# A change to a kernel

A Trainium2 kernel in raw Bass. Each change is traced through the code before it is run; then its result is given, and at the end why.

## The kernel

This version passes the check below. Parts that the changes do not touch are left out, as marked.

~~~python
from contextlib import ExitStack
import numpy as np
import concourse.bass as bass
from concourse import mybir
F32 = mybir.dt.float32
F16 = mybir.dt.float16
I32 = mybir.dt.int32
ACT = mybir.ActivationFunctionType
ALU = mybir.AluOpType
P = 128
H_SCALE = 2.0 ** 8
W_SCALE = 2.0 ** 7
G_SCALE = H_SCALE * W_SCALE
X_SCALE = 2.0 ** 4
WX_SCALE = G_SCALE / X_SCALE
# ... lines 16 to 24 stand in the diff
                  bias_columns, bias_rows, turned_wih, turned_whh, turned_lin, bl, rgcn_w, out):
    N, C = x.shape
    E = src.shape[0]
    T = E // N
    NR = rgcn_w.shape[0]
    K = N // P
    G = 4 * C
    HN = N // 2
    XS = len(BY_ONEHOT)
    DEEP = 5
    SLOTS = DEEP * K
# ... lines 36 to 40 left out
    def picked_nodes(e):
        return slice(0, HN if BY_ONEHOT[e] == HALF else N)
    def rows_count(turn, k):
        return sum(k in gathered_tiles(t) for u, (_, t) in enumerate(fetched[:turn + 1]) if u % DEEP == turn % DEEP)
    TILES = E // P
    NM = 12
    GR = NM // 2
# ... lines 48 to 58 left out
    AHEAD = 4
# ... lines 60 to 64 left out
    with ExitStack() as ctx:
        early, recurrent_only = ctx.enter_context(ExitStack()), ctx.enter_context(ExitStack())
        def sb_early(name, shape, dt):
            return early.enter_context(nc.sbuf_tensor(name, shape, dt))
        def sb_recurrent(name, shape, dt):
            return recurrent_only.enter_context(nc.sbuf_tensor(name, shape, dt))
        def sb(name, shape, dt):
            return ctx.enter_context(nc.sbuf_tensor(name, shape, dt))
        def sem(name):
            return ctx.enter_context(nc.semaphore(name))
        def pair(name):
            return [sem(f"{name}_{h}") for h in range(2)]
        gates = ctx.enter_context(nc.psum_tensor("gates", [P, 2, 2, 2 * HN], F32))
        work = ctx.enter_context(nc.psum_tensor("work", [P, 4, 512], F32))
# ... lines 79 to 85 stand in the diff
        sum_bank = [work[:, b, 0:HN] for b in (3, 2)]
        turned_bank = [work[:, b, 0:HN] for b in (1, 0)]
        whhT = [sb_early(f"whhT{l}", [P, G], F32) for l in range(2)]
# ... lines 89 to 96 stand in the diff
        msg_hi = sb("msg_hi", [P, AHEAD, GR, C], F16)
        wih_hi = [sb_recurrent(f"wih_hi{l}", [P, G], F16) for l in (1, 0)][::-1]
        wih_lo = [sb_recurrent(f"wih_lo{l}", [P, G], F16) for l in range(2)]
        src_onehot = sb_recurrent("src_onehot", [P, XS, K, N], F16)
        x_hi = sb_recurrent("x_hi", [P, K, C], F16)
        x_lo = sb_recurrent("x_lo", [P, K, C], F16)
        xg_hi = sb_recurrent("xg_hi", [P, 2, N], F16)
        xg_lo = sb_recurrent("xg_lo", [P, 2, N], F16)
# ... lines 105 to 114 left out
        edge_rows = sb("edge_rows", [P, 2, NG, C], F32)
        msg_full = sb("msg_full", [P, 2, GR, C], F32)
        table2_sb = sb("table2_sb", [P, K, NR * C], F32)
        picked = sb("picked", [P, 2, NPE * P], F16)
        x2 = sb("x2", [P, K, C], F32)
        yT = sb("yT", [P, N], F32)
# ... lines 121 to 127 stand in the diff
        bl2_col = sb("bl2_col", [P, 1], F32)
        bl2_rows = sb("bl2_rows", [P, C], F32)
        rgcn_sb = sb("rgcn_sb", [P, NR, C], F32)
        src_steps = sb("src_steps", [P, T, K], I32)
# ... lines 132 to 138 left out
        code_tiles = sb("code_tiles", [PT, P], F16)
        dst_edges = sb("dst_edges", [P, TILES], I32)
        norm_edges = sb("norm_edges", [P, TILES], F32)
# ... lines 142 to 148 stand in the diff
        block_iota_i = sb("block_iota_i", [P, K], I32)
        block_iota = sb("block_iota", [P, K], F32)
        xT = sb("xT", [P, N], F32)
        xT_biased = sb("xT_biased", [P, N], F32)
        rgcn_centred = sb("rgcn_centred", [P, NR * C], F32)
        wihT = [sb(f"wihT{l}", [P, G], F32) for l in range(2)]
        whh_hi = [sb(f"whh_hi{l}", [P, G], F16) for l in range(2)]
        whh_lo = [sb(f"whh_lo{l}", [P, G], F16) for l in range(2)]
# ... lines 157 to 162 stand in the diff
        h1T = sb("h1T", [P, N], F32)
        stats = sb("stats", [P, K, 6], F32)
# ... lines 165 to 178 left out
        bias_loaded = sem("bias_loaded")
        src_loaded = sem("src_loaded")
# ... lines 181 to 190 left out
        ident_ready = sem("ident_ready")
        eps_ready = sem("eps_ready")
        iota_ready = sem("iota_ready")
        edge_ready = sem("edge_ready")
# ... lines 195 to 204 stand in the diff
        wih_lo_ready = sem("wih_lo_ready")
        x_turned = sem("x_turned")
        x_gathered = [sem(f"x_gathered_{part}") for part in ("hi", "lo")]
        xg_hi_ready = sem("xg_hi_ready")
        xg_lo_ready = sem("xg_lo_ready")
# ... lines 210 to 214 left out
        table_taken = pair("table_taken")
        table_stored = sem("table_stored")
        rows_in = [sem(f"rows_in{s}") for s in range(SLOTS)]
        gates0 = pair("gates0")
        gates1 = pair("gates1")
        if_ready = pair("if_ready")
        g_ready = pair("g_ready")
        o_ready = pair("o_ready")
# ... lines 223 to 252 left out
        edge_rows_in = [[sem(f"edge_rows_in{b}_{n}") for n in range(NG)] for b in range(2)]
# ... lines 254 to 279 left out
        product_bank = [gate_bank[0], gate_bank[1], work[:, 0, :], work[:, 2, :], work[:, 3, :], gate_bank[2]]
        def product_banks(c):
            return product_bank if c + 1 < BLOCKS else [*product_bank[:3], gate_bank[2]]
        def relation(c, n, r):
            return product_banks(c)[n][:, r * C:(r + 1) * C]
# ... lines 285 to 290 stand in the diff
            return l * T + t + 1
        def store_half(engine, h):
            engine.wait_ge(result_ready, 2 * (h + 1))
            engine.dma_start(out[h * HN:(h + 1) * HN, :].rearrange("(k p) c -> p k c", p=P),
                             result[:, 2 * h:2 * (h + 1), :]).then_inc(result_stored, 16)
        block = ctx.enter_context(nc.Block())
# ... lines 297 to 308 stand in the diff
                store_chunk(0, k)
            sp.dma_start(lin_in[:, :, :], turned_lin).then_inc(lin_loaded, 16)
            sp.dma_start(wihT[1][:, :], turned_wih[1]).then_inc(wih_loaded[1], 16)
            sp.dma_start(whhT[1][:, :], turned_whh[1]).then_inc(whh_loaded[1], 16)
            sp.dma_start(bl1_col[:, :], bl[0].rearrange("(p a) -> p a", a=1)).then_inc(bl_loaded, 16)
            sp.dma_start(bl2_col[:, :], bl[1].rearrange("(p a) -> p a", a=1)).then_inc(bl_loaded, 16)
            sp.dma_start(bl2_rows[:, :], bl[1].partition_broadcast(P)).then_inc(bl_loaded, 16)
            sp.dma_start(rgcn_sb[:, :, :], rgcn_w.rearrange("r i o -> i r o")).then_inc(rgcn_loaded, 16)
            sp.dma_start(src_tiles[:, :], src[0:PT * P].rearrange("(t p) -> t p", p=P)).then_inc(edges_loaded, 16)
            for buf, a in ((rel_picked, rel_cols[:, 0:PT]), (src_edges, src_cols[:, PT:]), (rel_edges, rel_cols[:, PT:]),
                           (dst_edges, dst_cols), (norm_edges, norm_cols)):
                sp.dma_start(buf[:, :], a).then_inc(edges_loaded, 16)
            sp.wait_ge(code_computed, 1)
            sp.dma_start(code_table, code_tiles[:, :]).then_inc(code_stored, 16)
            sp.wait_ge(code_stored, 16)
            for c in range(BLOCKS):
                sp.wait_ge(h_full_ready[0], T // 4 + 2 * c)
# ... lines 326 to 330 left out
            for k in range(K):
                sp.wait_ge(msg_taken[k % 2], k // 2 + 1)
                sp.dma_start(msg_table[k * P:(k + 1) * P, :], table2_sb[:, k, :]).then_inc(msg_stored, 16)
            store_half(sp, 0)
            sp.wait_ge(result_stored, 32)
        @block.gpsimd
        def _(pool):
            pool.memset(ident[:, :], 0.0).then_inc(ident_ready, 1)
            pool.wait_ge(ident_ready, 1)
            pool.affine_select(out=ident[:, :], in_=ident[:, :], compare_op=ALU.not_equal, fill=1.0, base=0,
                               pattern=[[-1, P]], channel_multiplier=1).then_inc(ident_ready, 1)
            pool.iota(node_iota_i[:, :], pattern=[[1, N]], base=0, channel_multiplier=0).then_inc(iota_ready, 1)
            pool.iota(block_iota_i[:, :], pattern=[[P, K]], base=0, channel_multiplier=1).then_inc(iota_ready, 1)
            pool.wait_ge(iota_ready, 2)
# ... lines 345 to 354 stand in the diff
                    pool.indirect_dma_start(
                        rows[:, j * K + k, :], None, gate_table[l],
                        bass.IndirectOffsetOnAxis(src_steps[:, t, k:k + 1], axis=0)
                        ).then_inc(rows_in[j * K + k], 16)
# ... lines 359 to 369 left out
        def _(act):
# ... lines 371 to 374 left out
            def high_of_wih(l):
                act.wait_ge(wih_loaded[l], 16)
                act.activation(wih_hi[l][:, :], wihT[l][:, :], ACT.Copy, scale=WX_SCALE).then_inc(wih_hi_ready, 1)
            def high_of_x(half, nodes):
# ... lines 379 to 404 stand in the diff
            def high_of_h(h, counted):
                act.wait_ge(h_full_ready[h], counted)
                act.activation(h_hi[:, h, :], h_full[:, h, :], ACT.Copy).then_inc(h_hi_ready[h], 1)
            def gates_i_f(h, counted):
                act.wait_ge(gates0[h], counted)
                act.activation(act_if[:, h, :], gates[:, h, 0, :], ACT.Sigmoid, scale=1 / G_SCALE).then_inc(if_ready[h], 1)
            def biased_i_f(l, h, counted, wanted):
                act.wait_ge(gates0[h], counted)
                for gate in wanted:
                    ins = act.activation(act_if[:, h, gate * HN:(gate + 1) * HN], gates[:, h, 0, gate * HN:(gate + 1) * HN],
                                         ACT.Sigmoid, scale=1 / G_SCALE, bias=bias_cols[:, l, gate:gate + 1])
                ins.then_inc(if_ready[h], 1)
# ... lines 417 to 420 left out
            def gate_o(h, bias):
                act.activation(act_o[:, h, :], gates[:, h, 1, HN:], ACT.Sigmoid, scale=1 / G_SCALE, bias=bias
                               ).then_inc(o_ready[h], 1)
            act.wait_ge(cols_ready, 1)
            for l in range(2):
                for t in range(T):
                    now = l * T + t + 1
                    bias_g, bias_o = ([bias_cols[:, l, gate:gate + 1] if picked_half(t, h) else 0.0 for h in range(2)]
# ... lines 429 to 438 stand in the diff
                            act.activation(linT[:, a, :], lin_in[:, a, :], ACT.Copy, scale=scale).then_inc(lin_ready, 1)
                    if l == 0 and t == DIRECT[2]:
                        high_of_wih(1)
                    if l == 1 and t == DIRECT[1]:
                        act.activation(rgcn_hi[:, :], rgcn_sb[:, :, :].rearrange("p r c -> p (r c)"), ACT.Copy,
                                       scale=W_SCALE).then_inc(rgcn_hi_ready, 1)
# ... lines 445 to 450 left out
                    gate_g(0, now, bias_g[0])
                    gate_o(0, bias_o[0])
# ... lines 453 to 459 stand in the diff
                        gate_o(1, bias_o[1])
                    else:
                        i_f(1)
                        gate_g(1, now, bias_g[1])
                        tanh_of_cell(0, now)
                        gate_o(1, bias_o[1])
# ... lines 466 to 471 stand in the diff
                                   bias=bl1_col[:, :]).then_inc(h1T_ready, 1)
                if l == 0:
# ... lines 474 to 476 left out
                    for h in range(2):
                        act.wait_ge(x_turned, h + 1)
# ... lines 479 to 485 stand in the diff
            act.wait_ge(tanh_ready[1], 2 * T)
            act.wait_ge(turned_sum_done, 1)
            act.activation(yT[:, 0:HN], turned_bank[0], ACT.Copy).then_inc(yT_ready[0], 1)
# ... lines 489 to 515 left out
            for k, c, first, end in groups():
# ... lines 517 to 519 left out
                for m, (by_pe, n) in enumerate(tiles):
                    if first > 0 and m == GR // 2 and c + 1 < BLOCKS:
                        take_picked(c + 1)
                    if by_pe:
                        act.wait_ge(multiplied, PE_FIRST[c] + n + 1)
                        act.activation(msg_full[:, k % 2, m, :], relation(c, n, 0), ACT.Copy,
                                       scale=pick_scale[:, 0, edge_column(c, first + m)]).then_inc(first_relation, 1)
                    else:
                        act.wait_ge(edge_rows_in[c % 2][n], 16 * slot_fills(c, n))
                        act.activation(msg_full[:, k % 2, m, :], edge_rows[:, c % 2, n, :], ACT.Copy,
                                       scale=norm_edges[:, edge_column(c, first + m)]).then_inc(rows_taken, 1)
# ... lines 531 to 537 left out
                act.activation(msg_hi[:, k % AHEAD, 0:end - first, :], msg_full[:, k % 2, 0:end - first, :], ACT.Copy).then_inc(msg_hi_ready, 1)
# ... lines 539 to 547 left out
        def _(dve):
            def high_of_whh(l):
                dve.wait_ge(whh_loaded[l], 16)
                dve.tensor_scalar(whh_hi[l][:, :], whhT[l][:, :], W_SCALE, None,
                                  op0=ALU.mult).then_inc(whh_hi_ready, 1)
            def low_of_wih(l):
                dve.wait_ge(wih_hi_ready, l + 1)
                dve.scalar_tensor_tensor(wih_lo[l][:, :], wihT[l][:, :], WX_SCALE, wih_hi[l][:, :],
                                         op0=ALU.mult, op1=ALU.subtract).then_inc(wih_lo_ready, 1)
            def low_of_x(half, nodes, counted):
                dve.wait_ge(x_hi_ready, counted)
                dve.scalar_tensor_tensor(x_lo[:, half, :].rearrange("p k c -> p (k c)"), nodes, X_SCALE,
                                         x_hi[:, half, :].rearrange("p k c -> p (k c)"),
                                         op0=ALU.mult, op1=ALU.subtract).then_inc(x_lo_ready, 1)
            def low_of_whh(l):
                dve.wait_ge(whh_hi_ready, l + 1)
# ... lines 564 to 578 stand in the diff
                dve.tensor_copy(bias_parts[0:2, l, :], bias_in[:, l, :]).then_inc(bias_ready, 1)
            def low_of_bias(l):
                dve.wait_ge(bias_ready, 2 * l + 1)
                dve.tensor_tensor(bias_parts[LO:LO + 2, l, :], bias_in[:, l, :], bias_parts[0:2, l, :],
                                  ALU.subtract).then_inc(bias_ready, 1)
# ... lines 584 to 596 stand in the diff
            dve.tensor_tensor(bias_cols[:, :, :], bias_in_cols[:, :, 0, :], bias_in_cols[:, :, 1, :], ALU.add
                              ).then_inc(cols_ready, 1)
            low_of_wih(0)
            low_of_x(slice(0, K), x_nodes[:, :, :].rearrange("p k c -> p (k c)"), 1)
            def table_part(l, k):
# ... lines 602 to 610 stand in the diff
                base, tiles = PE_FIRST[PICK_BLOCKS[region]], PE_FIRST[PICK_BLOCKS[region + 1]] - PE_FIRST[PICK_BLOCKS[region]]
                first, end = (q * tiles // PICK_PIECES[region] for q in (piece, piece + 1))
                dve.tensor_scalar(pick_onehot[region][:, b, first * P:end * P], code[:, (base + first) * P:(base + end) * P],
                                  block_iota[:, b:b + 1], None, op0=ALU.is_equal).then_inc(pick_onehot_ready, 1)
            def centre_weights():
                dve.wait_ge(mean_ready, 1)
                dve.tensor_tensor(rgcn_centred[:, :], rgcn_sb[:, :, :].rearrange("p r c -> p (r c)"),
                                  work[:, 0, 0:NR * C], ALU.subtract).then_inc(centred_ready, 1)
            def new_h(h, counted):
                dve.wait_ge(tanh_ready[h], counted)
                dve.scalar_tensor_tensor(h_full[:, h, :], act_o[:, h, :], H_SCALE, tanh_c[:, h, :],
                                         op0=ALU.mult, op1=ALU.mult).then_inc(h_full_ready[h], 1)
# ... lines 623 to 626 left out
            def first_cell(h):
                dve.wait_ge(g_ready[h], l * T + 1)
                dve.tensor_tensor(cell[:, h, :], act_if[:, h, 0:HN], act_g[:, h, :], ALU.mult).then_inc(c_ready[h], 1)
# ... lines 630 to 633 left out
            def products(h, now):
                dve.wait_ge(if_ready[h], now)
# ... lines 636 to 643 left out
            def before_steps(l):
                if l == 1:
                    centre_weights()
                    for h in range(2):
# ... lines 648 to 654 stand in the diff
            def beside_first_layer(t):
                if t == 4:
                    dve.tensor_copy(node_iota[:, :], node_iota_i[:, :])
                elif t == 5:
# ... lines 659 to 662 left out
                elif t == 7:
                    dve.scalar_tensor_tensor(msg_index[:, :], src_edges[:, :], float(NR), rel_edges[:, :],
                                             op0=ALU.mult, op1=ALU.add).then_inc(edge_ready, 1)
                elif t == 10:
                    high_of_bias(1)
# ... lines 668 to 678 stand in the diff
                    dve.tensor_scalar(xT_biased[:, :], xT[:, :], bl2_col[:, :], None, op0=ALU.add
                                      ).then_inc(residual_ready, 1)
                elif 19 <= t < 19 + K:
# ... lines 682 to 691 left out
                elif 24 <= t < 24 + NR:
                    dve.wait_ge(scales_ready, 1)
                    dve.scalar_tensor_tensor(pick_scale[:, t - 24, :], rel_picked[:, :], float(t - 24), norm_scaled[:, :],
                                             op0=ALU.is_equal, op1=ALU.mult).then_inc(scales_ready, 1)
            for l in range(2):
# ... lines 697 to 705 stand in the diff
                for t in range(1, T):
                    now, step = l * T + t + 1, l * (T - 1) + t
                    spare = [s for s in range(DIRECT[1] + 6, T) if s not in DIRECT]
                    if l == 1 and t in spare[:K * PICK_PIECES[1]]:
                        build_pick(1, spare.index(t))
# ... lines 711 to 720 stand in the diff
                            dve.wait_ge(rgcn_hi_ready, 1)
                            dve.scalar_tensor_tensor(rgcn_lo[:, :], rgcn_sb[:, :, :].rearrange("p r c -> p (r c)"), W_SCALE,
                                                     rgcn_hi[:, :], op0=ALU.mult, op1=ALU.subtract).then_inc(rgcn_lo_ready, 1)
# ... lines 724 to 732 left out
            def link(ins):
                steps[0] += 1
                ins.then_inc(ln, 1)
# ... lines 736 to 748 left out
            def normalise(dest, ready):
                for k in range(K):
                    dve.tensor_scalar(dest[:, k, :], summed(k), mean_var[:, k, 0:1], rstd[:, k:k + 1],
                                      op0=ALU.subtract, op1=ALU.mult).then_inc(ready, 1)
# ... lines 753 to 757 left out
            dve.tensor_tensor(yT[:, HN:], turned_bank[1], xT_biased[:, HN:], ALU.add).then_inc(yT_ready[1], 1)
            deviation(0)
            normalise(x2, x2_ready)
            def take_table(k):
                dve.wait_ge(msg_projected, k + 1)
                dve.tensor_scalar(table2_sb[:, k, :], gate_bank[k][:, 0:NR * C], rstd[:, k:k + 1], None,
                                  op0=ALU.mult).then_inc(msg_taken[1], 1)
# ... lines 765 to 773 left out
            def build_dst(k, c, first, end, wanted=slice(None)):
                if k >= AHEAD:
                    dve.wait_ge(msg_free, k - AHEAD + 1)
                for m in range(first, end)[wanted]:
                    dve.tensor_scalar(dst_onehot[k % AHEAD * GR + m - first], node_iota[:, :], dst_f[:, edge_column(c, m)], None,
                                      op0=ALU.is_equal).then_inc(onehot_ready, 1)
# ... lines 780 to 790 left out
            for k, c, first, end in groups():
# ... lines 792 to 802 left out
                dve.tensor_tensor(msg_lo[:, k % AHEAD, 0:end - first, :], msg_full[:, k % 2, 0:end - first, :],
                                  msg_hi[:, k % AHEAD, 0:end - first, :], ALU.subtract).then_inc(msg_lo_ready, 1)
# ... lines 805 to 812 left out
        def _(pe):
# ... lines 814 to 816 left out
            def project(l, inT, k, first=False, last=False):
                return pe.matmul(table_bank[l][k], inT[:, k * P:(k + 1) * P], wihT[l][:, :], start=first, stop=last,
                                 skip_group_check=True)
            def keep_warm(bank, n):
                for _ in range(n):
                    pe.matmul(bank, zeros16[:, 0:P], zeros16[:, :], start=True, stop=True)
# ... lines 823 to 829 stand in the diff
                        mm = pe.matmul(x_part_bank(l, e, part)[:, picked_nodes(e)], x_part[:, k, :], src_onehot[:, e, k, picked_nodes(e)], start=(k == 0),
                                       stop=(k == K - 1), skip_group_check=True)
                    mm.then_inc(x_gathered[part], 1)
            def gathered_part(l, e, h, b, last=False):
                for q, gate in enumerate(BANKS[b]):
                    for n, (w, x_part) in enumerate(((wih_hi, xg_hi), (wih_lo, xg_hi), (wih_hi, xg_lo))):
                        mm = pe.matmul(gates[:, h, b, q * HN:(q + 1) * HN], w[l][:, gate * P:(gate + 1) * P],
                                       x_part[:, e % 2, h * HN:(h + 1) * HN], start=(q == 0 and n == 0),
# ... lines 838 to 882 stand in the diff
                hi, lo = whh_hi[l], whh_lo[l]
                def input_part(h, b):
                    for q, gate in enumerate(BANKS[b]):
                        for k in range(2):
                            pe.matmul(gates[:, h, b, q * HN + k * P:q * HN + (k + 1) * P],
                                      rows[:, j * K + 2 * h + k, gate * P:(gate + 1) * P], ident[:, :], is_transpose=True,
                                      start=(q == 0 and k == 0), stop=False, skip_group_check=True)
                def products(h, b, weights, state, last=False):
                    for q, gate in enumerate(BANKS[b]):
                        for w in weights:
                            mm = pe.matmul(gates[:, h, b, q * HN:(q + 1) * HN], w[:, gate * P:(gate + 1) * P],
                                           state[:, h, :], start=False, stop=last and q == 1,
                                           skip_group_check=True)
                    return mm
                def recurrent(h, split):
                    pe.wait_ge(h_hi_ready[h], split)
                    products(h, 0, (hi, lo), h_hi)
                    pe.wait_ge(h_lo_ready[h], split)
# ... lines 901 to 931 stand in the diff
                    for h in range(2):
                        recurrent(h, l * (T - 1) + t)
                def linear_turned(h):
                    pe.matmul(turned_bank[h], linT[:, 3, :], h1T[:, h * HN:(h + 1) * HN], start=(h == 1), stop=False,
                              skip_group_check=True)
                def sage_node_major(h):
                    pe.wait_ge(h_full_ready[h], T * (l + 1))
                    for k in range(2):
                        mm = pe.matmul(sum_bank[h][:, k * P:(k + 1) * P], h_full[:, h, k * P:(k + 1) * P],
                                       linT[:, 2, :], start=False, stop=(k == 1), skip_group_check=True)
                    mm.then_inc(sage_done, 1)
# ... lines 943 to 945 left out
                def sage_turned(h):
                    pe.wait_ge(h_full_ready[h], T * (l + 1))
                    pe.matmul(sage_bank[h], linT[:, 0, :], h_full[:, h, :], start=False, stop=True,
                              skip_group_check=True).then_inc(sage_done, 1)
                if l == 0:
                    pe.wait_ge(whh_hi_ready, 2)
                    pe.wait_ge(whh_lo_ready, 2)
                    pe.wait_ge(bias_ready, 4)
# ... lines 954 to 957 left out
                    pe.wait_ge(o_ready[0], T)
# ... lines 959 to 961 left out
                    pe.wait_ge(src_taken, XS)
# ... lines 963 to 968 left out
                    pe.wait_ge(o_ready[1], T)
                    add_bias(1, 2, first=True)
                    def turn_x(h):
                        for n in range(2):
                            k = 2 * h + n
                            mm = pe.transpose(x_bank[h][:, n * P:(n + 1) * P], h1T[:, k * P:(k + 1) * P], ident[:, :])
# ... lines 975 to 1010 left out
            def pick(c):
# ... lines 1012 to 1015 left out
                for h, ends in enumerate(pick_parts(c)):
# ... lines 1017 to 1022 left out
                    for part, x2_part in enumerate((x2_hi, x2_lo)):
                        for k in range(K):
                            if c == 0 and h == 0:
                                pe.wait_ge((x2_hi_ready, x2_lo_ready)[part], 1 + k // 2)
                            mm = pe.matmul(pick_bank(c, h, part)[:, 0:end - first], x2_part[:, k, :], pick_onehot[region][:, k, first:end],
# ... lines 1028 to 1030 left out
            def multiply(c):
                for n in range(PE_TILES[c]):
# ... lines 1033 to 1038 left out
                    for i, (part, w) in enumerate(((0, rgcn_hi), (0, rgcn_lo), (1, rgcn_hi))):
                        mm = pe.matmul(product_banks(c)[n][:, 0:NR * C], picked[:, part, n * P:(n + 1) * P], w[:, :],
# ... lines 1041 to 1047 left out
            def add_messages(k, count, part):
                for m in range(count):
                    mm = pe.matmul(work[:, 1, :], part[:, k % AHEAD, m, :], dst_onehot[k % AHEAD * GR + m], start=False, stop=False,
# ... lines 1051 to 1071 left out
            for h in range(2):
                pe.wait_ge(aggT_ready, h + 1)
                for k in range(2):
                    mm = pe.matmul(sum_bank[h][:, k * P:(k + 1) * P], aggT[:, h * HN + k * P:h * HN + (k + 1) * P],
# ... lines 1076 to 1118 left out
~~~

## The check

Each version is built for the chip and then run in the instruction-level simulator with its race detector on. The run must end, and the outputs must be finite and agree with the reference within bounds. A version can fail by a data race, a semaphore race, a deadlock, NaN or inf, wrong values, a read of memory that it has not written, or a refusal by the build. The simulator fills memory that was never written with NaN and refuses most reads of bytes that still belong to an earlier tile.

## Change 1, to the kernel above

~~~diff
--- before.py
+++ after.py
@@ -16,9 +16,11 @@
 EPS = 1e-5
 LO = 32
 WARM = 6
-DIRECT = (1, 3, 12)
+DIRECT = (1, 2, 12)
 HALF = 21
 BY_ONEHOT = (0,) + DIRECT + (HALF,)
+BUILT = (2, 3, 4, 0, 1)
+SPREAD = {1: 3, 2: 4, 4: 0, 5: 1}
 GATE_I, GATE_F, GATE_G, GATE_O = range(4)
 BANKS = ((GATE_I, GATE_F), (GATE_G, GATE_O))
 def build_program(nc, x, src, rel, turned_x, direct_rows, step_columns, src_cols, rel_cols, dst_cols, norm_cols,
@@ -79,7 +81,8 @@
         gate_bank = [gates[:, b // 2, b % 2, :] for b in range(4)]
         table_bank = [[gate_bank[2], gate_bank[3], work[:, 2, :], work[:, 3, :]],
                       [gate_bank[0], gate_bank[1], gate_bank[2], work[:, 2, :]]]
-        src_bank = [gate_bank[0], gate_bank[1], work[:, 2, :], work[:, 3, :], work[:, 2, :]]
+        src_bank = [work[:, 0, :], work[:, 1, :], gate_bank[0], work[:, 2, :], work[:, 3, :]]
+        row_bank = [[work[:, 0, 0:HN], work[:, 1, 0:HN]], [work[:, 2, 0:HN], work[:, 3, 0:HN]]]
         sage_bank = [work[:, 2, 0:HN], work[:, 1, 0:HN]]
         x_bank = [gate_bank[3][:, 0:HN], work[:, 3, 0:HN]]
         pick_pair = {(1, 1): (gate_bank[3], work[:, 3, :])}
@@ -89,8 +92,8 @@
         lin_in = sb_early("lin_in", [P, 4, C], F32)
         src_direct = sb_early("src_direct", [XS, N], I32)
         bias_in = sb_early("bias_in", [2, 2, G], F32)
-        src_rows16 = sb_early("src_rows16", [XS, N], F16)
-        row_pick = sb_early("row_pick", [XS, XS], F16)
+        src_rows16 = sb_early("src_rows16", [P, N], F16)
+        row_pick = sb_early("row_pick", [P, XS], F16)
         src_direct16 = sb_early("src_direct16", [P, XS, N], F16)
         early.close()
         pick_onehot = [sb("pick_onehot0", [P, K, PE_FIRST[PICK_BLOCKS[1]] * P], F16)]
@@ -121,7 +124,7 @@
         aggT = sb("aggT", [P, N], F32)
         x_nodes = sb("x_nodes", [P, K, C], F32)
         pick_onehot += [sb("pick_onehot1", [P, K, (PE_FIRST[PICK_BLOCKS[2]] - PE_FIRST[PICK_BLOCKS[1]]) * P], F16), last_onehot]
-        bias_parts = sb("bias_parts", [LO + 2, 2, G], F16)
+        bias_parts = sb("bias_parts", [P, 2, G], F16)
         bias_in_cols = sb("bias_in_cols", [P, 2, 2, 4], F32)
         bias_cols = sb("bias_cols", [P, 2, 4], F32)
         bl1_col = sb("bl1_col", [P, 1], F32)
@@ -142,7 +145,7 @@
         dst_f = sb("dst_f", [P, TILES], F32)
         ident = sb("ident", [P, P], F32)
         mean_of_rows = sb("mean_of_rows", [P, P], F32)
-        ones16 = sb("ones16", [LO + 2, P], F16)
+        ones16 = sb("ones16", [P, P], F16)
         zeros16 = sb("zeros16", [P, 512], F16)
         node_iota_i = sb("node_iota_i", [P, N], I32)
         node_iota = sb("node_iota", [P, N], F16)
@@ -157,6 +160,8 @@
         linT = sb("linT", [P, 4, C], F32)
         rows = sb("rows", [P, SLOTS, G], F32)
         table_sb = rows[:, 0:K, :]
+        def x_rows(e, k):
+            return rows[:, (DEEP - 1) * K + k, e * C:(e + 1) * C]
         h_full = sb("h_full", [P, 2, HN], F32)
         h_hi = sb("h_hi", [P, 2, HN], F16)
         h_lo = sb("h_lo", [P, 2, HN], F16)
@@ -195,10 +200,15 @@
         bias_zeroed = sem("bias_zeroed")
         bias_ready = sem("bias_ready")
         src_rows_loaded = sem("src_rows_loaded")
+        rows_zeroed = sem("rows_zeroed")
         src_rows_ready = sem("src_rows_ready")
         src_spread = sem("src_spread")
         src_taken = sem("src_taken")
         onehot_built = sem("onehot_built")
+        x_rows_in = [sem(f"x_rows_in{k}") for k in range(K)]
+        rows_turned = sem("rows_turned")
+        rows_hi_ready = sem("rows_hi_ready")
+        rows_lo_ready = sem("rows_lo_ready")
         x_hi_ready = sem("x_hi_ready")
         x_lo_ready = sem("x_lo_ready")
         wih_hi_ready = sem("wih_hi_ready")
@@ -285,6 +295,10 @@
         def groups():
             return [(k, *group) for k, group in enumerate((c, first, end) for c, ends in enumerate(ENDS)
                                                           for first, end in zip(ends, ends[1:]))]
+        def table_owner(k):
+            return 0 if k in (0, 3) else 1
+        def pickings(l, e):
+            return e - 1 if l == 0 else XS - 2 + e + 1
         def x_part_bank(l, e, part):
             return pick_pair.get((l, e), (work[:, 0, :], work[:, 1, :]))[part]
         def steps_done(l, t):
@@ -297,12 +311,13 @@
         @block.sync
         def _(sp):
             def store_chunk(l, k):
-                sp.wait_ge(table_taken[k % 2], l * (K // 2) + k // 2 + 1)
+                sp.wait_ge(table_taken[table_owner(k)], l * (K // 2) + k // 2 + 1)
                 sp.dma_start(gate_table[l][k * P:(k + 1) * P, :], table_sb[:, k, :]).then_inc(table_stored, 16)
+            sp.dma_start(src_steps[:, 0:2, :], step_columns[:, 0:2, :]).then_inc(src_loaded, 16)
+            sp.dma_start(bias_in[:, :, :], bias_rows).then_inc(bias_loaded, 16)
             sp.dma_start(src_direct[:, :], direct_rows).then_inc(src_rows_loaded, 16)
-            sp.dma_start(bias_in[:, :, :], bias_rows).then_inc(bias_loaded, 16)
             sp.dma_start(bias_in_cols[:, :, :, :], bias_columns).then_inc(cols_loaded, 16)
-            sp.dma_start(src_steps[:, :, :], step_columns).then_inc(src_loaded, 16)
+            sp.dma_start(src_steps[:, 2:, :], step_columns[:, 2:, :]).then_inc(src_loaded, 16)
             sp.wait_ge(x_loaded, 16)
             sp.dma_start(whhT[0][:, :], turned_whh[0]).then_inc(whh_loaded[0], 16)
             for k in range(K):
@@ -345,10 +360,19 @@
             pool.tensor_copy(block_iota[:, :], block_iota_i[:, :]).then_inc(iota_ready, 1)
             pool.memset(eps_col[:, :], EPS).then_inc(eps_ready, 1)
             pool.wait_ge(src_loaded, 16)
+            for e in range(2):
+                for k in range(K):
+                    pool.indirect_dma_start(
+                        x_rows(e, k), None, x,
+                        bass.IndirectOffsetOnAxis(src_steps[:, e, k:k + 1], axis=0)
+                        ).then_inc(x_rows_in[k], 16)
+            pool.wait_ge(src_loaded, 32)
             for turn, (l, t) in enumerate(fetched):
                 j = turn % DEEP
                 if turn == 0 or fetched[turn - 1][0] != l:
                     pool.wait_ge(table_stored, 16 * K * (l + 1))
+                if turn == DEEP - 1:
+                    pool.wait_ge(rows_turned, 4)
                 if turn >= DEEP:
                     pool.wait_ge(gates1[1], steps_done(*fetched[turn - DEEP]))
                 for k in gathered_tiles(t):
@@ -379,26 +403,29 @@
                 act.activation(x_hi[:, half, :].rearrange("p k c -> p (k c)"), nodes, ACT.Copy, scale=X_SCALE
                                ).then_inc(x_hi_ready, 1)
             def take_x(l, e):
-                act.wait_ge(x_gathered[0], l * XS + e + 1)
+                act.wait_ge(x_gathered[0], pickings(l, e))
                 act.activation(xg_hi[:, e % 2, picked_nodes(e)], x_part_bank(l, e, 0)[:, picked_nodes(e)], ACT.Copy
                                ).then_inc(xg_hi_ready, 1)
             def table_part(l, k):
                 act.wait_ge(projected, l * K + k + 1)
-                act.activation(table_sb[:, k, :], table_bank[l][k], ACT.Copy, scale=G_SCALE).then_inc(table_taken[k % 2], 1)
+                act.activation(table_sb[:, k, :], table_bank[l][k], ACT.Copy, scale=G_SCALE).then_inc(table_taken[0], 1)
             def take_src(e):
-                act.wait_ge(src_spread, e + 1)
+                act.wait_ge(src_spread, BUILT.index(e) + 1)
                 act.activation(src_direct16[:, e, :], src_bank[e], ACT.Copy).then_inc(src_taken, 1)
-            take_src(0)
+            def high_of_rows(e, h):
+                act.wait_ge(rows_turned, 2 * e + h + 1)
+                act.activation(xg_hi[:, e, h * HN:(h + 1) * HN], row_bank[e][h], ACT.Copy, scale=X_SCALE
+                               ).then_inc(rows_hi_ready, 1)
+            take_src(2)
             high_of_wih(0)
-            take_src(1)
             act.wait_ge(nodes_loaded, 16)
             high_of_x(slice(0, K), x_nodes[:, :, :].rearrange("p k c -> p (k c)"))
             table_part(0, 0)
-            table_part(0, 2)
+            high_of_rows(0, 0)
+            table_part(0, 3)
+            high_of_rows(0, 1)
             act.wait_ge(whh_loaded[0], 16)
             act.activation(whh_hi[0][:, :], whhT[0][:, :], ACT.Copy, scale=W_SCALE).then_inc(whh_hi_ready, 1)
-            take_x(0, 0)
-            take_src(2)
             def tanh_of_cell(h, counted):
                 act.wait_ge(c_ready[h], counted)
                 act.activation(tanh_c[:, h, :], cell[:, h, :], ACT.Tanh).then_inc(tanh_ready[h], 1)
@@ -429,10 +456,12 @@
                                       for gate in (GATE_G, GATE_O))
                     if t > 0:
                         high_of_h(1, now - 1)
-                        if t + 1 in BY_ONEHOT:
+                        if l == 0 and t == 1:
+                            high_of_rows(1, 1)
+                        elif t + 1 in BY_ONEHOT:
                             take_x(l, BY_ONEHOT.index(t + 1))
-                    if l == 0 and t in (1, 2):
-                        take_src(t + 2)
+                    if l == 0 and t in SPREAD:
+                        take_src(SPREAD[t])
                     if l == 0 and t == DIRECT[1]:
                         act.wait_ge(lin_loaded, 16)
                         for a, scale in enumerate((1 / H_SCALE, 1.0) * 2):
@@ -453,7 +482,7 @@
                     if t == 0:
                         tanh_of_cell(0, now)
                         if l == 0:
-                            take_x(l, 1)
+                            high_of_rows(1, 0)
                         high_of_h(0, now)
                         i_f(1)
                         gate_g(1, now, bias_g[1])
@@ -466,6 +495,8 @@
                         if t + 1 < T:
                             high_of_h(0, now)
                     tanh_of_cell(1, now)
+                    if l == 0 and t == 0:
+                        take_x(0, 2)
                 def sage_relu(h):
                     act.wait_ge(sage_done, h + 1)
                     act.activation(h1T[:, h * HN:(h + 1) * HN], sage_bank[h], ACT.Relu,
@@ -479,7 +510,7 @@
                         high_of_x(slice(2 * h, 2 * h + 2), x_bank[h])
                     act.wait_ge(table_stored, 16 * K)
                     table_part(1, 0)
-                    table_part(1, 2)
+                    table_part(1, 3)
                     take_x(1, 0)
                     take_x(1, 1)
             act.preload_act_table(ACT.Sqrt)
@@ -564,15 +595,21 @@
                 dve.scalar_tensor_tensor(whh_lo[l][:, :], whhT[l][:, :], W_SCALE, whh_hi[l][:, :],
                                          op0=ALU.mult, op1=ALU.subtract).then_inc(whh_lo_ready, 1)
             def take_x(l, e):
-                dve.wait_ge(x_gathered[1], l * XS + e + 1)
+                dve.wait_ge(x_gathered[1], pickings(l, e))
                 dve.tensor_copy(xg_lo[:, e % 2, picked_nodes(e)], x_part_bank(l, e, 1)[:, picked_nodes(e)]
                                 ).then_inc(xg_lo_ready, 1)
-            def build_onehot(e):
-                dve.wait_ge(src_taken, e + 1)
-                for b in range(K):
-                    ins = dve.tensor_scalar(src_onehot[:, e, b, :], src_direct16[:, e, :], block_iota[:, b:b + 1],
-                                            None, op0=ALU.is_equal)
-                ins.then_inc(onehot_built, 1)
+            def build_onehot(e, blocks=range(K)):
+                dve.wait_ge(src_taken, BUILT.index(e) + 1)
+                for b in blocks:
+                    ins = dve.tensor_scalar(src_onehot[:, e, b, picked_nodes(e)], src_direct16[:, e, picked_nodes(e)],
+                                            block_iota[:, b:b + 1], None, op0=ALU.is_equal)
+                    if b == K - 1:
+                        ins.then_inc(onehot_built, 1)
+            def low_of_rows(e, h):
+                dve.wait_ge(rows_hi_ready, 2 * e + h + 1)
+                dve.scalar_tensor_tensor(xg_lo[:, e, h * HN:(h + 1) * HN], row_bank[e][h], X_SCALE,
+                                         xg_hi[:, e, h * HN:(h + 1) * HN], op0=ALU.mult, op1=ALU.subtract
+                                         ).then_inc(rows_lo_ready, 1)
             def high_of_bias(l):
                 dve.wait_ge(bias_zeroed, 1)
                 dve.wait_ge(bias_loaded, 16)
@@ -584,13 +621,14 @@
             dve.memset(zeros16[:, :], 0.0).then_inc(warm_ready, 1)
             dve.memset(ones16[:, :], 1.0)
             dve.memset(bias_parts[:, :, :], 0.0).then_inc(bias_zeroed, 1)
+            dve.memset(src_rows16[:, :], 0.0).then_inc(rows_zeroed, 1)
             dve.memset(mean_of_rows[:, :], 1.0 / P)
             dve.wait_ge(ident_ready, 2)
-            dve.tensor_copy(row_pick[:, :], ident[0:XS, 0:XS])
+            dve.tensor_copy(row_pick[:, :], ident[:, 0:XS])
+            dve.wait_ge(rows_zeroed, 1)
             dve.wait_ge(src_rows_loaded, 16)
-            dve.tensor_copy(src_rows16[:, :], src_direct[:, :]).then_inc(src_rows_ready, 1)
+            dve.tensor_copy(src_rows16[0:XS, :], src_direct[:, :]).then_inc(src_rows_ready, 1)
             dve.wait_ge(iota_ready, 3)
-            build_onehot(0)
             high_of_bias(0)
             low_of_bias(0)
             dve.wait_ge(cols_loaded, 16)
@@ -602,9 +640,11 @@
                 dve.wait_ge(projected, l * K + k + 1)
                 dve.tensor_scalar(table_sb[:, k, :], table_bank[l][k], G_SCALE, None, op0=ALU.mult).then_inc(table_taken[1], 1)
             table_part(0, 1)
-            table_part(0, 3)
-            build_onehot(1)
-            take_x(0, 0)
+            table_part(0, 2)
+            low_of_rows(0, 0)
+            build_onehot(2, range(0, 2))
+            low_of_rows(0, 1)
+            build_onehot(2, range(2, K))
             low_of_whh(0)
             def build_pick(region, n):
                 piece, b = divmod(n, K)
@@ -648,7 +688,7 @@
                         low_of_x(slice(2 * h, 2 * h + 2), x_bank[h], 2 + h)
                     dve.wait_ge(table_stored, 16 * K)
                     table_part(1, 1)
-                    table_part(1, 3)
+                    table_part(1, 2)
                     take_x(1, 0)
                     take_x(1, 1)
                     dve.wait_ge(code_loaded, 16 * BLOCKS)
@@ -668,11 +708,12 @@
                 elif t == 11:
                     low_of_bias(1)
                 elif 14 <= t < 14 + K:
-                    dve.wait_ge(src_taken, XS)
-                    ins = dve.tensor_scalar(src_onehot[:, XS - 1, t - 14, 0:HN], src_direct16[:, XS - 1, 0:HN],
-                                            block_iota[:, t - 14:t - 13], None, op0=ALU.is_equal)
-                    if t == 13 + K:
-                        ins.then_inc(onehot_built, 1)
+                    build_onehot(4, range(t - 14, t - 13))
+                elif 27 <= t < 27 + K:
+                    build_onehot(0, range(t - 27, t - 26))
+                elif t in (8, 9, 13, 31):
+                    b = (8, 9, 13, 31).index(t)
+                    build_onehot(1, range(b, b + 1))
                 elif t == 18:
                     dve.wait_ge(bl_loaded, 48)
                     dve.wait_ge(x_loaded, 16)
@@ -697,9 +738,11 @@
                 before_steps(l)
                 build_picks(range(0, 6))
                 first_cell(0)
+                if l == 0:
+                    low_of_rows(1, 0)
                 new_h(0, l * T + 1)
                 if l == 0:
-                    take_x(l, 1)
+                    take_x(0, 2)
                 low_of_h(0, l * (T - 1) + 1)
                 first_cell(1)
                 new_h(1, l * T + 1)
@@ -711,10 +754,12 @@
                     if l == 0:
                         beside_first_layer(t)
                     low_of_h(1, step)
-                    if t + 1 in BY_ONEHOT:
+                    if l == 0 and t == 1:
+                        low_of_rows(1, 1)
+                    elif t + 1 in BY_ONEHOT:
                         take_x(l, BY_ONEHOT.index(t + 1))
-                    if l == 0 and t in DIRECT[:-1]:
-                        build_onehot(DIRECT.index(t) + 2)
+                    if l == 0 and t == DIRECT[1]:
+                        build_onehot(3)
                     elif l == 1 and t in DIRECT:
                         build_picks(range(2 * DIRECT.index(t) + 6, 2 * DIRECT.index(t) + 8))
                         if t == DIRECT[2]:
@@ -823,7 +868,7 @@
             pe.wait_ge(warm_ready, 1)
             keep_warm(work[:, 0, :], WARM)
             def gather_x(l, e):
-                pe.wait_ge(onehot_built, e + 1)
+                pe.wait_ge(onehot_built, BUILT.index(e) + 1)
                 for part, x_part in enumerate((x_hi, x_lo)):
                     for k in range(K):
                         pe.wait_ge((x_hi_ready, x_lo_ready)[part], 1 if l == 0 else 2 + k // 2)
@@ -838,45 +883,51 @@
                                        stop=(last and q == 1 and n == 2), skip_group_check=True)
                 return mm
             def gathered_taken(l, e):
-                pe.wait_ge(xg_hi_ready, l * XS + e + 1)
-                pe.wait_ge(xg_lo_ready, l * XS + e + 1)
+                pe.wait_ge(xg_hi_ready, pickings(l, e))
+                pe.wait_ge(xg_lo_ready, pickings(l, e))
+            def turn_rows(e, h):
+                for k in (2 * h, 2 * h + 1):
+                    pe.wait_ge(x_rows_in[k], 16 * (e + 1))
+                    mm = pe.transpose(row_bank[e][h][:, (k - 2 * h) * P:(k - 2 * h + 1) * P], x_rows(e, k), ident[:, :])
+                mm.then_inc(rows_turned, 1)
             def first_gates(l):
-                gathered_taken(l, 0)
                 for h in range(2):
-                    if h or l:
-                        pe.wait_ge(table_taken[0], 1 if l == 0 else K)
-                        pe.wait_ge(table_taken[1], 1 if l == 0 else K // 2 + 1)
-                    if h and l:
-                        gathered_taken(l, 1)
+                    if l == 0:
+                        pe.wait_ge(rows_lo_ready, h + 1)
+                        if h == 0:
+                            pe.wait_ge(src_taken, 1)
+                        else:
+                            pe.wait_ge(table_taken[0], 1)
+                            pe.wait_ge(table_taken[1], 1)
+                    else:
+                        pe.wait_ge(table_taken[0], K)
+                        pe.wait_ge(table_taken[1], K)
+                        gathered_taken(l, h)
                     gathered_part(l, 0, h, 0, True).then_inc(gates0[h], 1)
                     gathered_part(l, 0, h, 1, True).then_inc(gates1[h], 1)
-                    if h == 0 and l == 0:
-                        gather_x(l, 1)
             def spread_src(e):
-                if e in (2, 3):
-                    pe.wait_ge(table_taken[e % 2], K // 2)
-                if e == 4:
-                    pe.wait_ge(src_taken, 3)
-                pe.matmul(src_bank[e], row_pick[:, e:e + 1].to_broadcast([XS, P]), src_rows16[:, :], start=True, stop=True
+                pe.matmul(src_bank[e], row_pick[:, e:e + 1].to_broadcast([P, P]), src_rows16[:, :], start=True, stop=True
                           ).then_inc(src_spread, 1)
+            pe.wait_ge(ident_ready, 2)
             pe.wait_ge(src_rows_ready, 1)
-            spread_src(0)
-            spread_src(1)
-            keep_warm(work[:, 0, :], 1)
+            spread_src(2)
+            keep_warm(work[:, 0, :], 2)
             pe.wait_ge(x_loaded, 16)
             pe.wait_ge(wih_loaded[0], 16)
             for k in range(K):
                 project(0, xT, k, first=True)
-            pe.wait_ge(bias_ready, 2)
-            for k in range(K):
+                if k == 0:
+                    pe.wait_ge(bias_ready, 2)
                 add_bias(0, k, last=True).then_inc(projected, 1)
-            gather_x(0, 0)
-            spread_src(2)
+                if k == 2:
+                    turn_rows(0, 0)
+            turn_rows(0, 1)
             pe.wait_ge(wih_hi_ready, 1)
             pe.wait_ge(wih_lo_ready, 1)
-            pe.wait_ge(src_taken, 2)
             first_gates(0)
-            pe.wait_ge(ident_ready, 2)
+            pe.wait_ge(table_taken[1], 2)
+            turn_rows(1, 0)
+            gather_x(0, 2)
             pe.wait_ge(whh_hi_ready, 1)
             pe.wait_ge(whh_lo_ready, 1)
             for l in range(2):
@@ -901,31 +952,46 @@
                     products(h, 0, (hi,), h_lo, True).then_inc(gates0[h], 1)
                     products(h, 1, (hi, lo), h_hi)
                     products(h, 1, (hi,), h_lo, True).then_inc(gates1[h], 1)
+                def picked_input(t, h):
+                    before, e = l * T + t, BY_ONEHOT.index(t)
+                    if l == 0 and t == 1:
+                        pe.wait_ge(rows_lo_ready, 2 + h + 1)
+                    else:
+                        gathered_taken(l, e)
+                    pe.wait_ge(if_ready[h], before)
+                    gathered_part(l, e, h, 0)
+                    pe.wait_ge(o_ready[h], before)
+                    gathered_part(l, e, h, 1)
+                def gathered_input(t, h):
+                    before = l * T + t
+                    for k in (2 * h, 2 * h + 1):
+                        pe.wait_ge(rows_in[j * K + k], 16 * rows_count(turn, k))
+                    pe.wait_ge(if_ready[h], before)
+                    input_part(h, 0)
+                    pe.wait_ge(o_ready[h], before)
+                    input_part(h, 1)
                 for t in range(1, T):
-                    before = l * T + t
-                    if t in BY_ONEHOT:
-                        e = BY_ONEHOT.index(t)
-                        gathered_taken(l, e)
+                    if l == 0 and t == 1:
+                        picked_input(t, 0)
+                        pe.wait_ge(table_taken[0], 2)
+                        turn_rows(1, 1)
+                        recurrent(0, l * (T - 1) + t)
+                        picked_input(t, 1)
+                        spread_src(SPREAD[t])
+                        recurrent(1, l * (T - 1) + t)
+                        continue
                     if t not in DIRECT:
                         turn = fetched.index((l, t))
                         j = turn % DEEP
                     for h in range(2):
                         if picked_half(t, h):
-                            pe.wait_ge(if_ready[h], before)
-                            gathered_part(l, e, h, 0)
-                            pe.wait_ge(o_ready[h], before)
-                            gathered_part(l, e, h, 1)
+                            picked_input(t, h)
                         else:
-                            for k in (2 * h, 2 * h + 1):
-                                pe.wait_ge(rows_in[j * K + k], 16 * rows_count(turn, k))
-                            pe.wait_ge(if_ready[h], before)
-                            input_part(h, 0)
-                            pe.wait_ge(o_ready[h], before)
-                            input_part(h, 1)
-                            if h == 0 and t + 1 in BY_ONEHOT:
-                                gather_x(l, BY_ONEHOT.index(t + 1))
-                    if l == 0 and t in (1, 2):
-                        spread_src(t + 2)
+                            gathered_input(t, h)
+                        if h == 0 and t + 1 in BY_ONEHOT:
+                            gather_x(l, BY_ONEHOT.index(t + 1))
+                    if l == 0 and t in SPREAD:
+                        spread_src(SPREAD[t])
                     if l == 1 and t == HALF + 2:
                         pe.wait_ge(residual_ready, 1)
                         pe.matmul(turned_bank[0], ident[:, :], xT_biased[:, 0:HN], start=True, stop=False, skip_group_check=True)
~~~

### Trace

**Step 1. The diff, in order.**
- Constants: `DIRECT = (1, 2, 12)`, so `BY_ONEHOT` is (0, 1, 2, 12, 21) and XS = 5. `BUILT` and `SPREAD` are new.
- Banks: `src_bank` is changed to work 0, work 1, gate bank 0, work 2 and work 3, and `row_bank` is work 0/1 and work 2/3.
- `src_rows16`, `row_pick`, `bias_parts` and `ones16` go to 128 partitions.
- `x_rows` aliases `rows` slots 16..19.
- New semaphores: `rows_zeroed`, `x_rows_in[k]`, `rows_turned`, `rows_hi_ready`, `rows_lo_ready`.
- Helpers `table_owner` and `pickings`.
- SP: `src_steps` is loaded in two DMAs, both on `src_loaded`.
- Pool: eight gathers of x, on `x_rows_in[k]`.
- ACT: `take_x`, `take_src`, `table_part`, `high_of_rows` and their places.
- DVE: one-hot building in pieces, `low_of_rows`, new t branches.
- PE: `turn_rows`, `first_gates`, `spread_src`, step t = 1 special, `gather_x` for any h == 0.

**Step 2. Space and operands.** An allocation reserves its bytes on every partition, so the four taller buffers do not grow. `bias_parts` and `ones16` are memset whole. `src_rows16` is memset whole, and `dve.wait_ge(rows_zeroed, 1)` stands before the copy into rows 0..4. `row_pick` is copied from all 128 rows of `ident`, after `ident_ready` 2. Nothing unwritten reaches `spread_src`.

**Step 3. Do the spread and one-hot counts agree?** PE spreads 2, then 3 (t = 1), 4 (t = 2), 0 (t = 4) and 1 (t = 5). `BUILT.index` gives 0, 1, 2, 3, 4, and ACT takes them in that order. DVE ends the builds as e = 2 at the start, 3 at t = 2, 4 at t = 17, 0 at t = 30 and 1 at t = 31. The counts follow `BUILT`. NR and T are not printed as numbers; the branch at 27 would shadow the `pick_scale` branch if NR were 4, and t = 31 needs T of at least 32. The printed lines do not decide this.

**Step 4. `x_gathered` counts.** `pickings(0, e)` gives 1, 2, 3 for e = 2, 3, 4, and `pickings(1, e)` gives 4..8. Layer 0 issues `gather_x` three times and layer 1 five. They match, for `xg_hi_ready` and `xg_lo_ready` as well.

**Step 5. PSUM at the start.** `spread_src(2)` fills gate bank 0. `first_gates(0)` at h = 0 overwrites it after `pe.wait_ge(src_taken, 1)`. At h = 1 it writes gate banks 2 and 3 after one `table_taken` from each engine: ACT's part 0 and DVE's part 1. `turn_rows(0, h)` uses work 0 and 1, and `rows_lo_ready` 1 and 2 are waited for before `gather_x(0, 2)` rewrites them. `turn_rows(1, 0)` reuses work 2 after `table_taken[1]` 2, which is DVE's part 2. `turn_rows(1, 1)` reuses work 3 after `table_taken[0]` 2, which is ACT's part 3. Each bank is free in time.

**Step 6. Later bank reuse.** `spread_src(3)` at t = 1 writes work 2 after `picked_input(1, 0)` has waited for `rows_lo_ready` 3. `spread_src(4)` writes work 3 after count 4 was waited for at t = 1. Work 0 and 1 at t = 4 and 5 follow `gathered_taken(0, 2)` at t = 2. `gather_x(0, 3)` at t = 11 comes after recurrent waits on ACT results issued later than `take_src(1)`. No conflict.

**Step 7. xg slots and deadlock.** e = 2 reuses slot 0, and `take_x(0, 2)` waits for matmuls issued after `first_gates(0)`. The tensor engine page states that matmuls complete in order, so those reads are over. At t = 1 PE waits for `rows_lo_ready` 4 after `turn_rows(1, 1)`; ACT reaches `high_of_rows(1, 1)` after `high_of_h(1, 1)`, which rests on step 0 only. No cycle. The pool wait `rows_turned` 4 at turn 4 guards slots 16..19 and is met at t = 1.

**Step 8. The split load of `src_steps`.** SP issues `src_steps[:, 0:2, :]` with +16 on `src_loaded`, and later `src_steps[:, 2:, :]` with +16 on the same semaphore. Between them SP has three DMA starts and no wait. Pool does `pool.wait_ge(src_loaded, 16)` and then reads `src_steps[:, 0, k]` as offsets. Does 16 mean that the first load landed? The Trainium skill's DMA page says a DMA's 16 counts come from engines that finish independently, and that two in-flight DMAs sharing one semaphore can fill each other's count. Twelve from the first and four from the second also make 16. Nothing makes SP hold the second load until Pool has seen the first. The wait can be met by different increments.

**Step 9. The same question for `x_rows_in[k]`.** Pool's loop issues e = 0, k = 0..3 and then e = 1, k = 0..3, with no wait inside. For k = 0, two gathers each add 16 to `x_rows_in[0]`. `turn_rows(0, 0)` waits for `16 * (e + 1)` = 16 and transposes `x_rows(0, 0)`. At that point both gathers may be in flight, and increments of the e = 1 gather can supply part of the 16. Sharing Pool's queue does not order them: the same page says completion is not first-in-first-out per issuing engine. The waits for 32 at e = 1 are totals and sound; the waits for 16 at e = 0 are not.

**Step 10. Do other shared DMA semaphores have this form?** `rows_in[j * K + k]` is refilled only after `pool.wait_ge(gates1[1], ...)`, whose matmuls waited for the earlier fill. `bl_loaded` is waited for at 48, a total of three DMAs. `table_stored` is waited for at 16 * K, and the stores of layer 1 follow table parts that wait for it. These close; only the two new partial waits stay open.

**Step 11. Weighing.** Banks, counts and slots hold on the printed lines. The faults are the wait for `src_loaded` 16 of 32 and the waits for `x_rows_in[k]` 16 of 32, each with two unordered DMAs incrementing. The first is met earliest, before any gather. Stale offsets or rows would be the consequence, but the detector should name the semaphore first. The doubt is whether the simulator treats one queue's DMAs as ordered. The forecast is a semaphore race.

Verdict before the run: it fails with a semaphore race (chance of passing: 30 in 100).

### Result

The version failed with a semaphore race.

~~~text
SemaphoreRace: SP (I-56) increments semaphore 106:src_loaded from 16 to 32 and is not ordered after Pool (I-140)'s wait for it >= 16, which can be met by SP (I-52) (incremented it to 16) and also by this update: on hardware the wait may pass after either.
~~~

## Trying a fix

Step 8 found it: SP I-52 and I-56 are the two `src_steps` loads, and Pool I-140 waits for 16 while `src_loaded` can reach 32. Step 9's `x_rows_in[k]` has the same slip. Each partial wait needs its own count, without delaying the later transfers.

~~~diff
--- before.py
+++ after.py
@@ -184,4 +184,5 @@
         bias_loaded = sem("bias_loaded")
         src_loaded = sem("src_loaded")
+        later_src_loaded = sem("later_src_loaded")
         cols_loaded = sem("cols_loaded")
         cols_ready = sem("cols_ready")
@@ -318,5 +319,5 @@
             sp.dma_start(src_direct[:, :], direct_rows).then_inc(src_rows_loaded, 16)
             sp.dma_start(bias_in_cols[:, :, :, :], bias_columns).then_inc(cols_loaded, 16)
-            sp.dma_start(src_steps[:, 2:, :], step_columns[:, 2:, :]).then_inc(src_loaded, 16)
+            sp.dma_start(src_steps[:, 2:, :], step_columns[:, 2:, :]).then_inc(later_src_loaded, 16)
             sp.wait_ge(x_loaded, 16)
             sp.dma_start(whhT[0][:, :], turned_whh[0]).then_inc(whh_loaded[0], 16)
@@ -366,6 +367,7 @@
                         x_rows(e, k), None, x,
                         bass.IndirectOffsetOnAxis(src_steps[:, e, k:k + 1], axis=0)
-                        ).then_inc(x_rows_in[k], 16)
-            pool.wait_ge(src_loaded, 32)
+                        ).then_inc(x_rows_in[2 * e + k // 2], 16)
+            pool.wait_ge(src_loaded, 16)
+            pool.wait_ge(later_src_loaded, 16)
             for turn, (l, t) in enumerate(fetched):
                 j = turn % DEEP
@@ -888,5 +890,5 @@
             def turn_rows(e, h):
                 for k in (2 * h, 2 * h + 1):
-                    pe.wait_ge(x_rows_in[k], 16 * (e + 1))
+                    pe.wait_ge(x_rows_in[2 * e + h], 32)
                     mm = pe.transpose(row_bank[e][h][:, (k - 2 * h) * P:(k - 2 * h + 1) * P], x_rows(e, k), ident[:, :])
                 mm.then_inc(rows_turned, 1)
~~~

Each `src_steps` load now has its own semaphore. The four `x_rows_in` semaphores each count one pair of gathers, and `turn_rows(e, h)` waits for the whole 32, so no uncounted increment can satisfy it. Only one semaphore is added, and no wait cycle appears. The remaining risk is a fault the first one hid, chiefly buffers that reuse the early space while the spreads and one-hot builds now read it later. That rests on left-out lines; a pass is likelier than not. Chance of passing: 74 in 100.

The patched version passed the check.

The run confirms that the message is gone and that the four edits pass the check together; the patched version was not run on a chip. The patch cures the fault. It gives up one overlap: `turn_rows(e, h)` now waits for both gathers of its pair before the first transpose. The `x_rows_in` part was not run alone, so no run proves it. The forecast's risk in the early buffers rested on left-out lines.

## Why change 1 failed

The Trainium skill's DMA page gives the rule: a DMA's 16 counts come from engines that finish independently, so DMAs in flight on one semaphore can fill each other's count. Before the change one DMA loaded `src_steps`, so a wait for 16 had one source. A chip would be exposed too: the gathers could take offsets that have not landed, and the page reports stale reads on trn2 from such sharing.

The trace in hindsight. Step 8 decided it: two loads on one semaphore, and the second ordered neither after Pool's wait for 16 nor after the increments which that wait counts. Step 9's sharing is absent from the patched version, where each semaphore's wait for 32 is the total of its two gathers.

The result settles step 11's doubt for SP: starting both loads from one queue did not order their increments for the checker. Step 3 left NR and T open; the patched version keeps those branches, so for these inputs they met no check failure. Step 4's layer 1 count includes gathers for e = 0 and 1 that are left out. Step 10's claim that only two partial waits stay open covers the printed waits alone.

To carry over. When a change splits one DMA into two on the same semaphore, or issues several DMAs on one, check every wait below the total: unless the later DMA's increment is ordered after that wait, or after the increments that the wait counts, the count does not say which one landed.
